# Reordering of the setup-phase K, V and G projections, their PSUM placement and their evacuations in the gated cross-attention and FFN kernel

A Trainium2 kernel in raw Bass, reviewed for correctness before it was run.

## The reference

~~~python
import numpy as np
import jax
import jax.numpy as jnp
def _softmax(x, axis=-1):
    return jax.nn.softmax(x, axis=axis)
def _gelu(x):
    return jax.nn.gelu(x, approximate=True)
def _silu(x):
    return jax.nn.silu(x)
def _sigmoid(x):
    return jax.nn.sigmoid(x)
def _layernorm(x, axis=-1, eps=1e-05):
    m = jnp.mean(x, axis=axis, keepdims=True)
    v = jnp.var(x, axis=axis, keepdims=True)
    return (x - m) / jnp.sqrt(v + eps)
def _scatter_add(tgt, idx, src, axis=0):
    return tgt.at[idx].add(src)
def _segment_sum(src, seg, n):
    return jax.ops.segment_sum(src, seg, n)
kernel_name = 'mk_flamingo_gated_d1_seqx_r4_97c036'
def setup_inputs(seed: int=0):
    np.random.seed(seed)
    _w = jnp.asarray
    def _rec_inputs():
        import jax
        import jax.numpy as jnp
        _rk = jax.random.key(seed)
        x = 7.22e-05 + 1 * jax.random.normal(jax.random.fold_in(_rk, 1), (2, 1024, 256), jnp.float32)
        _lenS = 1024 - jax.random.randint(jax.random.fold_in(_rk, 7), (2,), 0, max(1, 1024 // 4) + 1, jnp.int32)
        _lenS2 = 77 - jax.random.randint(jax.random.fold_in(_rk, 8), (2,), 0, max(1, 77 // 4) + 1, jnp.int32)
        _ctx_1024P = jax.random.normal(jax.random.fold_in(_rk, 11), (2, 16, 256), jnp.float32)
        _ctx_1024c = jax.random.dirichlet(jax.random.fold_in(_rk, 511), 0.3 * jnp.ones((16,), jnp.float32), (2, 77))
        _ctx_1024t = jnp.einsum('bsk,bkd->bsd', _ctx_1024c, _ctx_1024P)
        _ctx_1024t = _ctx_1024t * jax.lax.rsqrt(jnp.mean(jnp.square(_ctx_1024t)) + 1e-12) * 0.953939
        ctx_1024 = 4.13588e-05 + 0.999923 * (_ctx_1024t + 0.3 * jax.random.normal(jax.random.fold_in(_rk, 611), (2, 77, 256), jnp.float32))
        _validS = jnp.arange(1024)[None, :] < _lenS[:, None]
        _validS2 = jnp.arange(77)[None, :] < _lenS2[:, None]
        _causal = jnp.tril(jnp.ones((1024, 1024), dtype=bool))
        mask_BxS2_bk0 = jnp.logical_not(jnp.broadcast_to(_validS2[:, :], (2, 77)))
        _g = jax.random.normal(jax.random.fold_in(_rk, 9001), (2, 1), jnp.float32)
        _g = jnp.sign(_g) * jnp.maximum(jnp.abs(_g), 1.0) + (_g == 0) * 1.0
        g_xattn = _g[0]
        g_ffn = _g[1]
        return (x, ctx_1024, mask_BxS2_bk0, g_xattn, g_ffn)
    x, ctx_1024, mask_BxS2_bk0, g_xattn, g_ffn = _rec_inputs()
    def _L0_xattn_setup():
        import jax, jax.numpy as jnp
        import numpy as np
        B, LQ, LK = (4, 512, 512)
        DQ = DK = DV = DH = 256
        def _xavier(key, shape):
            fan_out, fan_in = shape
            bound = float(np.sqrt(6.0 / (fan_in + fan_out)))
            return jax.random.uniform(key, shape, jnp.float32, -bound, bound)
        key = jax.random.key(seed)
        ks = jax.random.split(key, 6)
        query = jax.random.normal(ks[0], (B, LQ, DQ), jnp.float32)
        k_in = jax.random.normal(ks[1], (B, LK, DK), jnp.float32)
        key_mask = jax.random.randint(ks[2], (B, LK), 0, 2).astype(bool)
        Wk = _xavier(ks[3], (2 * DH, DK))
        bk = jnp.zeros((2 * DH,), jnp.float32)
        Wq = _xavier(ks[4], (DH, DQ))
        bq = jnp.zeros((DH,), jnp.float32)
        Wfc = _xavier(ks[5], (DV, DH))
        bfc = jnp.zeros((DV,), jnp.float32)
        return {'query': query, 'key': k_in, 'key_mask': key_mask, 'Wq': Wq, 'bq': bq, 'Wk': Wk, 'bk': bk, 'Wfc': Wfc, 'bfc': bfc}
    _L0_xattn_all = _L0_xattn_setup()
    _L0_xattn_in = {k: v for k, v in _L0_xattn_all.items() if k in ('Wq', 'bq', 'Wk', 'bk', 'Wfc', 'bfc')}
    del _L0_xattn_all
    def _L0_ffn_setup():
        import jax, jax.numpy as jnp
        import numpy as np
        import math
        D_IN = 256
        FEATURES = (1024, 1024, 256)
        BATCH, SEQ = (8, 512)
        def _conn_dense(kernel_bool, x):
            w = jnp.where(kernel_bool, jnp.float32(1.0), jnp.float32(-1.0))
            return x @ w
        key = jax.random.key(seed)
        kx, kk0, kk1, kk2 = jax.random.split(key, 4)
        x = jax.random.normal(kx, (BATCH, SEQ, D_IN), dtype=jnp.float32)
        k0 = jax.random.randint(kk0, (2 * D_IN, FEATURES[0]), 0, 2).astype(jnp.bool_)
        k1 = jax.random.randint(kk1, (FEATURES[0], FEATURES[1]), 0, 2).astype(jnp.bool_)
        k2 = jax.random.randint(kk2, (FEATURES[1], FEATURES[2]), 0, 2).astype(jnp.bool_)
        s0 = jnp.asarray(1.0 / math.sqrt(2 * D_IN), dtype=jnp.float32)
        s1 = jnp.asarray(1.0 / math.sqrt(FEATURES[0]), dtype=jnp.float32)
        s2 = jnp.asarray(1.0 / math.sqrt(FEATURES[1]), dtype=jnp.float32)
        return {'x': x, 'k0': k0, 'k1': k1, 'k2': k2, 's0': s0, 's1': s1, 's2': s2}
    _L0_ffn_all = _L0_ffn_setup()
    _L0_ffn_in = {k: v for k, v in _L0_ffn_all.items() if k in ('k0', 'k1', 'k2', 's0', 's1', 's2')}
    del _L0_ffn_all
    return {'x': x, 'ctx_1024': ctx_1024, 'mask_BxS2_bk0': mask_BxS2_bk0, 'g_xattn': g_xattn, 'g_ffn': g_ffn, 'L0_xattn_Wq': _L0_xattn_in['Wq'], 'L0_xattn_bq': _L0_xattn_in['bq'], 'L0_xattn_Wk': _L0_xattn_in['Wk'], 'L0_xattn_bk': _L0_xattn_in['bk'], 'L0_xattn_Wfc': _L0_xattn_in['Wfc'], 'L0_xattn_bfc': _L0_xattn_in['bfc'], 'L0_ffn_k0': _L0_ffn_in['k0'], 'L0_ffn_k1': _L0_ffn_in['k1'], 'L0_ffn_k2': _L0_ffn_in['k2'], 'L0_ffn_s0': _L0_ffn_in['s0'], 'L0_ffn_s1': _L0_ffn_in['s1'], 'L0_ffn_s2': _L0_ffn_in['s2']}
def reference(x, ctx_1024, mask_BxS2_bk0, g_xattn, g_ffn, L0_xattn_Wq, L0_xattn_bq, L0_xattn_Wk, L0_xattn_bk, L0_xattn_Wfc, L0_xattn_bfc, L0_ffn_k0, L0_ffn_k1, L0_ffn_k2, L0_ffn_s0, L0_ffn_s1, L0_ffn_s2):
    import jax
    import jax.numpy as jnp
    def _L0_xattn_ref(query, key, key_mask, Wq, bq, Wk, bk, Wfc, bfc):
        import jax, jax.numpy as jnp
        import numpy as np
        B, LQ, LK = (4, 512, 512)
        DQ = DK = DV = DH = 256
        def _xavier(key, shape):
            fan_out, fan_in = shape
            bound = float(np.sqrt(6.0 / (fan_in + fan_out)))
            return jax.random.uniform(key, shape, jnp.float32, -bound, bound)
        bs, timesteps, _ = key.shape
        dim = DH
        q = query @ Wq.T + bq
        c = (key @ Wk.T + bk).reshape(bs, timesteps, 2, dim)
        k = c[:, :, 0]
        v = c[:, :, 1]
        scores = jnp.einsum('bqd,bkd->bqk', q, k)
        scores = jnp.where(key_mask[:, None, :], -jnp.inf, scores)
        attn = jax.nn.softmax(scores, axis=-1)
        out = jnp.einsum('bqk,bkd->bqd', attn, v)
        out = out @ Wfc.T + bfc
        return out
    def _L0_ffn_ref(x, k0, k1, k2, s0, s1, s2):
        import jax, jax.numpy as jnp
        import numpy as np
        import math
        D_IN = 256
        FEATURES = (1024, 1024, 256)
        BATCH, SEQ = (8, 512)
        def _conn_dense(kernel_bool, x):
            w = jnp.where(kernel_bool, jnp.float32(1.0), jnp.float32(-1.0))
            return x @ w
        h = jnp.concatenate([x, -x], axis=-1)
        h = s0 * _conn_dense(k0, h)
        h = jax.nn.relu(h) * 2
        h = s1 * _conn_dense(k1, h)
        h = jax.nn.relu(h) * 2
        h = s2 * _conn_dense(k2, h)
        return h
    x = x + jnp.tanh(g_xattn[0]) * _L0_xattn_ref(_layernorm(x, axis=-1), ctx_1024, mask_BxS2_bk0, L0_xattn_Wq, L0_xattn_bq, L0_xattn_Wk, L0_xattn_bk, L0_xattn_Wfc, L0_xattn_bfc)
    x = x + jnp.tanh(g_ffn[0]) * _L0_ffn_ref(_layernorm(x, axis=-1), L0_ffn_k0, L0_ffn_k1, L0_ffn_k2, L0_ffn_s0, L0_ffn_s1, L0_ffn_s2)
    return x
_drawn_inputs = setup_inputs
def setup_inputs(seed=0):
    import zlib
    import numpy as np
    out = dict(_drawn_inputs(seed))
    spreads = {'L0_xattn_bq': (0.0, 0.1), 'L0_xattn_bk': (0.0, 0.1), 'L0_xattn_bfc': (0.0, 0.1)}
    factors = {}
    for name, (base, spread) in spreads.items():
        noise = np.random.default_rng([zlib.crc32(name.encode()), seed]).standard_normal(out[name].shape)
        drawn = base * np.exp(spread * noise) if base else spread * noise
        out[name] = jnp.asarray(drawn.astype(out[name].dtype))
    for name, factor in factors.items():
        out[name] = (out[name] * factor).astype(out[name].dtype)
    return out
~~~

## The kernel before

This version passed the check below.

~~~python
from contextlib import ExitStack
import numpy as np
import concourse.bass as bass
from concourse import mybir
P = 128
B, S, D, L, H = 2, 1024, 256, 77, 1024
CHUNK = 512
NC = B * S // CHUNK
CB = S // CHUNK
T = CHUNK // P
KD = D // P
KH = H // P
BL = B * L
HB = 2 * KH
TB = 512 // D
HALVES = T // TB
HALF = CHUNK // HALVES
W1_BY_ACT = 3
WARM_UP = 9
NF = 4
N_SCALE = 2.0 ** 10
W0_SCALE = 2.0 ** -4
W1_SCALE = 2.0 ** -10
OUT_SCALE = 4.0 / (N_SCALE * W0_SCALE * W1_SCALE)
MASKED = -1e30
EPS = 1e-5
STAT_STEPS = 2
RSTD_STEPS = 5
QUERY_STEPS = STAT_STEPS + RSTD_STEPS
NORM_STEPS = 4 + STAT_STEPS + RSTD_STEPS
X1_STEP = 4
def flamingo_kernel(nc, x, xT, ctxT, wkT, wvT, wq, wfcT, bias_cols, bfc, mask, scalars, k0, k1, k2, out):
    f32, f16, u8, i32 = mybir.dt.float32, mybir.dt.float16, mybir.dt.uint8, mybir.dt.int32
    ALU, ACT, AX = mybir.AluOpType, mybir.ActivationFunctionType, mybir.AxisListType
    x_rows = x.rearrange("(c p t) d -> p c t d", c=NC, p=P)
    out_rows = out.rearrange("(c p t) d -> p c t d", c=NC, p=P)
    ctx = ExitStack()
    with ctx:
        def sb(name, shape, dt=f32):
            return ctx.enter_context(nc.sbuf_tensor(name, shape, dt))
        def sem(name):
            return ctx.enter_context(nc.semaphore(name))
        x_sb = sb("x_sb", [P, NC, T, D])
        xT_sb = sb("xT_sb", [P, HALVES, KD, HALF])
        ctxT_sb = sb("ctxT_sb", [P, KD, BL])
        wkT_sb = sb("wkT_sb", [P, KD, D])
        wvT_sb = sb("wvT_sb", [P, KD, D])
        wq_sb = sb("wq_sb", [P, KD, D])
        wfcT_sb = sb("wfcT_sb", [P, KD, D])
        cols = sb("cols", [P, 6])
        bfc_sb = sb("bfc_sb", [L, D])
        mask_sb = sb("mask_sb", [P, BL], u8)
        scal = sb("scal", [P, 5])
        k0_sb = sb("k0_sb", [P, 2 * KD, H], u8)
        k1_sb = sb("k1_sb", [P, KH, H], u8)
        k2_sb = sb("k2_sb", [P, KH, D], u8)
        W0 = sb("W0", [P, KD, H], f16)
        W0_top = sb("W0_top", [P, KD, H], f16)
        W0_bottom = sb("W0_bottom", [P, KD, H], f16)
        W1 = sb("W1", [P, KH, H], f16)
        W2 = sb("W2", [P, KH, D], f16)
        ident = sb("ident", [P, P])
        ones = sb("ones", [P, P])
        wq_mean = sb("wq_mean", [P, 2, KD])
        wqc = sb("wqc", [P, KD, D])
        bq_wide = sb("bq_wide", [P, KD, P])
        KT = sb("KT", [P, B, KD, L])
        VT = sb("VT", [P, B, KD, L])
        warm_up = sb("warm_up", [P, 512], f16)
        G = sb("G", [P, KD, NC, L])
        key_bias = sb("key_bias", [P, NC, L])
        V2 = sb("V2", [L, NC, D])
        gates = sb("gates", [P, 2])
        gate_x = sb("gate_x", [P, NC])
        all_masked = sb("all_masked", [P, 4, B])
        signs = sb("signs", [P, 3, 2])
        weight_scale = sb("weight_scale", [P, 5])
        out_gate = sb("out_gate", [P, 3])
        class Rows:
            def __init__(self, name, n):
                self.stats = sb(f"{name}_stats", [P, n, 6])
                self.mean_var = sb(f"{name}_mean_var", [P, n, 2])
                self.var_eps = sb(f"{name}_var_eps", [P, n])
                self.std = sb(f"{name}_std", [P, n])
                self.guess = sb(f"{name}_guess", [P, n])
                self.newton = sb(f"{name}_newton", [P, 2, n])
                self.rstd = sb(f"{name}_rstd", [P, n])
                self.wait_bearer = sb(f"{name}_wait_bearer", [P, 2])
                self.step = sem(f"{name}_step")
                self.std_done = sem(f"{name}_std_done")
        queries = [Rows(f"queries{h}", TB) for h in range(HALVES)]
        norms = [Rows(f"norms{h}", TB) for h in range(HALVES)]
        scores = sb("scores", [P, T, L])
        neg_max = sb("neg_max", [P, T])
        probs = sb("probs", [P, T, L])
        prob_sum = sb("prob_sum", [P, T])
        row_scale = sb("row_scale", [P, 2, T])
        probsT = sb("probsT", [L, CHUNK])
        xn = sb("xn", [P, T, D])
        nT = [sb(f"nT_{h}", [P, KD, CHUNK], f16) for h in ("hi", "lo")]
        h1 = [sb(f"h1_{h}", [P, KH, CHUNK], f16) for h in ("hi", "lo")]
        h2 = [sb(f"h2_{h}", [P, KH, CHUNK], f16) for h in ("hi", "lo")]
        hid = [ctx.enter_context(nc.psum_tensor(f"hid{i}", [P, 512], f32)) for i in range(NF)]
        aux = [ctx.enter_context(nc.psum_tensor(f"aux{i}", [P, 512], f32)) for i in range(4)]
        ps_K, ps_V, ps_G = (h[:, 0:L * KD].rearrange("p (a b) -> p a b", a=KD) for h in hid[0:3])
        ps_qb, ps_V2 = hid[3][:, 0:L], [h[0:L, 0:D] for h in (hid[2], aux[2])]
        ps_scores, ps_probsT, ps_rows, ps_nT = ([aux[i], aux[j]] for i, j in ((0, 3), (1, 3), (2, 3), (0, 1)))
        ps_scores = [s[:, 0:TB * L].rearrange("p (t l) -> p t l", t=TB) for s in ps_scores]
        ps_rows = [s[:, :].rearrange("p (t d) -> p t d", t=TB) for s in ps_rows]
        ps_nT = [s[:, :].rearrange("p (k n) -> p k n", k=KD) for s in ps_nT]
        ctx_in, wk_in, wv_in, wq_in, wfc_in = sem("ctx_in"), sem("wk_in"), sem("wv_in"), sem("wq_in"), sem("wfc_in")
        cols_in, scal_in, mask_in, bfc_in = sem("cols_in"), sem("scal_in"), sem("mask_in"), sem("bfc_in")
        x_in = [sem(f"x_in{c}") for c in range(NC)]
        x_in_second = sem("x_in_second")
        xT_in = [sem(f"xT_in{h}") for h in range(HALVES)]
        k0_in, k1_in, k2_in = sem("k0_in"), [sem(f"k1_in{i}") for i in range(2)], sem("k2_in")
        ident_step = sem("ident_step")
        ones_set, warm_up_set = sem("ones_set"), sem("warm_up_set")
        setup_step = sem("setup_step")
        wqc_done, bq_wide_done = sem("wqc_done"), sem("bq_wide_done")
        K_mm, G_mm, qb_mm, V_mm, V2_mm = sem("K_mm"), sem("G_mm"), sem("qb_mm"), sem("V_mm"), sem("V2_mm")
        key_bias_done = sem("key_bias_done")
        KT_done, VT_done, G_done, V2_done = sem("KT_done"), sem("VT_done"), sem("G_done"), sem("V2_done")
        gates_done, weight_scale_done = sem("gates_done"), sem("weight_scale_done")
        W1_by_act_done = sem("W1_by_act_done")
        W0_parts_done, W0_done, W1_done, W2_done = (sem("W0_parts_done"), sem("W0_done"),
                                                     sem("W1_done"), sem("W2_done"))
        def half_sems(name):
            return [sem(f"{name}{h}") for h in range(HALVES)]
        scores_mm, neg_max_done, probs_done = map(half_sems, ("scores_mm", "neg_max_done", "probs_done"))
        probsT_mm, probsT_done, values_mm = map(half_sems, ("probsT_mm", "probsT_done", "values_mm"))
        xn_done, nT_mm, nT_hi_done, nT_lo_done = map(half_sems, ("xn_done", "nT_mm", "nT_hi_done", "nT_lo_done"))
        hidden_mm, hi_done, lo_done = sem("hidden_mm"), sem("hi_done"), sem("lo_done")
        rows_mm, rows_done = sem("rows_mm"), sem("rows_done")
        stored = sem("stored")
        block = ctx.enter_context(nc.Block())
        both = range(HALVES)
        def tiles_of(h):
            return range(h * TB, (h + 1) * TB)
        def span(h):
            return slice(h * TB, (h + 1) * TB)
        def groups_before(c, part):
            return HB * part if part is not None else HB * c + HB
        def columns(part):
            return slice(0, CHUNK) if part is None else slice(part * HALF, (part + 1) * HALF)
        def at(tensor, c):
            return tensor[:, c] if isinstance(c, int) else tensor[:, bass.ds(c, 1)]
        @block.sync
        def _(sp):
            sp.dma_start(ctxT_sb[:], ctxT).then_inc(ctx_in, 16)
            sp.dma_start(wkT_sb[:], wkT).then_inc(wk_in, 16)
            sp.dma_start(wq_sb[:], wq).then_inc(wq_in, 16)
            sp.dma_start(wvT_sb[:], wvT).then_inc(wv_in, 16)
            sp.dma_start(x_sb[:, 0, span(0)], x_rows[:, 0, span(0)]).then_inc(x_in[0], 16)
            sp.dma_start(xT_sb[:, 0], xT[:, 0, 0]).then_inc(xT_in[0], 16)
            sp.dma_start(wfcT_sb[:], wfcT).then_inc(wfc_in, 16)
            sp.dma_start(k0_sb[:], k0).then_inc(k0_in, 16)
            sp.dma_start(k1_sb[:, 0:KH // 2], k1[:, 0:KH // 2]).then_inc(k1_in[0], 16)
            sp.dma_start(x_sb[:, 0, span(1)], x_rows[:, 0, span(1)]).then_inc(x_in_second, 16)
            sp.dma_start(xT_sb[:, 1], xT[:, 0, 1]).then_inc(xT_in[1], 16)
            sp.dma_start(k1_sb[:, KH // 2:], k1[:, KH // 2:]).then_inc(k1_in[1], 16)
            sp.dma_start(k2_sb[:], k2).then_inc(k2_in, 16)
            for c in range(1, NC):
                sp.dma_start(x_sb[:, c], x_rows[:, c]).then_inc(x_in[c], 16)
            def load_xT(c):
                for h in both:
                    sp.wait_ge(scores_mm[h], c)
                    sp.dma_start(xT_sb[:, h], xT[:, c, h] if isinstance(c, int) else xT[:, bass.ds(c, 1), h])\
                        .then_inc(xT_in[h], 16)
            def store(c):
                sp.wait_ge(rows_done, T * c + T)
                sp.dma_start(at(out_rows, c), at(x_sb, c)).then_inc(stored, 16)
            load_xT(1)
            store(0)
            with sp.Fori(1, NC - 1) as c:
                load_xT(c + 1)
                store(c)
            for t in range(T):
                sp.wait_ge(rows_done, T * (NC - 1) + t + 1)
                sp.dma_start(out_rows[:, NC - 1, t], x_sb[:, NC - 1, t]).then_inc(stored, 16)
            sp.wait_ge(stored, 16 * (NC - 1 + T))
        @block.gpsimd
        def _(pool):
            pool.dma_start(cols[:], bias_cols).then_inc(cols_in, 16)
            pool.dma_start(scal[:], scalars.partition_broadcast(P)).then_inc(scal_in, 16)
            pool.dma_start(mask_sb[:], mask.partition_broadcast(P)).then_inc(mask_in, 16)
            pool.dma_start(bfc_sb[:], bfc.partition_broadcast(L)).then_inc(bfc_in, 16)
            nc.gpsimd.memset(ones[:], 1.0).then_inc(ones_set, 1)
            nc.gpsimd.memset(ident[:], 0.0).then_inc(ident_step, 1)
            pool.wait_ge(ident_step, 1)
            nc.gpsimd.affine_select(out=ident[:], in_=ident[:], compare_op=ALU.not_equal, fill=1.0, base=0,
                                    pattern=[[-1, P]], channel_multiplier=1).then_inc(ident_step, 1)
            pool.wait_ge(cols_in, 16)
            pool.wait_ge(ones_set, 1)
            for k in range(KD):
                nc.gpsimd.tensor_scalar(bq_wide[:, k], ones[:], cols[:, 2 * KD + k:2 * KD + k + 1], 0.0,
                                        ALU.mult, ALU.add).then_inc(bq_wide_done, 1)
            pool.wait_ge(weight_scale_done, 1)
            pool.wait_ge(k0_in, 16)
            for i, part in enumerate((W0_top, W0_bottom)):
                nc.gpsimd.tensor_scalar(part[:], k0_sb[:, i * KD:(i + 1) * KD], weight_scale[:, i:i + 1], 0.0,
                                        ALU.mult, ALU.add).then_inc(W0_parts_done, 1)
            pool.wait_ge(W0_parts_done, 2)
            nc.gpsimd.tensor_tensor(W0[:], W0_top[:], W0_bottom[:], ALU.add).then_inc(W0_done, 1)
            for k in range(W1_BY_ACT, KH):
                if k in (W1_BY_ACT, KH // 2):
                    pool.wait_ge(k1_in[k // (KH // 2)], 16)
                nc.gpsimd.tensor_scalar(W1[:, k], k1_sb[:, k], weight_scale[:, 2:3], weight_scale[:, 3:4],
                                        ALU.mult, ALU.add).then_inc(W1_done, 1)
            pool.wait_ge(k2_in, 16)
            nc.gpsimd.tensor_scalar(W2[:], k2_sb[:], 2.0, -1.0, ALU.mult, ALU.add).then_inc(W2_done, 1)
        @block.scalar
        def _(act):
            act.preload_act_table(ACT.Sqrt)
            def root_queries(c, halves):
                for h in halves:
                    act.wait_ge(queries[h].step, QUERY_STEPS * c + STAT_STEPS + 1)
                    nc.scalar.activation(queries[h].std[:], queries[h].var_eps[:],
                                         ACT.Sqrt).then_inc(queries[h].std_done, 1)
            def root_norms(c, halves):
                for h in halves:
                    act.wait_ge(norms[h].step, NORM_STEPS * (c + 1) - RSTD_STEPS + 1)
                    nc.scalar.activation(norms[h].std[:], norms[h].var_eps[:], ACT.Sqrt).then_inc(norms[h].std_done, 1)
            def exponentials(c, halves):
                for h in halves:
                    act.wait_ge(neg_max_done[h], c + 1)
                    for t in tiles_of(h):
                        nc.scalar.activation(probs[:, t], scores[:, t], ACT.Exp, bias=neg_max[:, t:t + 1], scale=1.0,
                                             accum_out=prob_sum[:, t:t + 1]).then_inc(probs_done[h], 1)
            def copy_probsT(c, halves):
                for h in halves:
                    act.wait_ge(probsT_mm[h], c + 1)
                    nc.scalar.activation(probsT[:, h * HALF:(h + 1) * HALF], ps_probsT[h][0:L, 0:HALF],
                                         ACT.Copy).then_inc(probsT_done[h], 1)
            def split_hi(c, halves):
                for h in halves:
                    act.wait_ge(nT_mm[h], c + 1)
                    nc.scalar.activation(nT[0][:, :, h * HALF:(h + 1) * HALF], ps_nT[h], ACT.Copy,
                                         scale=N_SCALE).then_inc(nT_hi_done[h], 1)
            def mlp(c, part, next_c, halves):
                tokens = columns(part)
                width = tokens.stop - tokens.start
                for n in range(HB):
                    h = (h1, h2)[n // KH][0]
                    act.wait_ge(hidden_mm, groups_before(c, part) + n + 1)
                    nc.scalar.activation(h[:, n % KH, tokens], hid[n % NF][:, 0:width], ACT.Relu).then_inc(hi_done, 1)
                    if halves and part != 1 and n == 6:
                        root_queries(next_c, halves)
                    if halves and n == 7:
                        exponentials(next_c, halves)
                    if halves and n == 9:
                        copy_probsT(next_c, halves)
                    if halves and n == 11:
                        root_norms(next_c, halves)
                    if part == 0 and n == 15:
                        root_queries(c + 1, both)
                if halves:
                    split_hi(next_c, halves)
            def evacuate_K(b):
                act.wait_ge(K_mm, b + 1)
                for m in range(KD):
                    nc.scalar.activation(KT[:, b, m], ps_K[:, m], ACT.Identity,
                                         bias=cols[:, m:m + 1]).then_inc(KT_done, 1)
            def evacuate_G(b):
                act.wait_ge(G_mm, b + 1)
                for c in range(b * CB, (b + 1) * CB):
                    nc.scalar.activation(G[:, :, c], ps_G, ACT.Copy).then_inc(G_done, 1)
            def evacuate_V(b):
                act.wait_ge(V_mm, b + 1)
                for m in range(KD):
                    nc.scalar.activation(VT[:, b, m], ps_V[:, m], ACT.Identity,
                                         bias=cols[:, KD + m:KD + m + 1]).then_inc(VT_done, 1)
            def scale_W1(k):
                nc.scalar.activation(W1[:, k], k1_sb[:, k], ACT.Identity, bias=weight_scale[:, 3:4],
                                     scale=weight_scale[:, 2:3]).then_inc(W1_by_act_done, 1)
            act.wait_ge(cols_in, 16)
            evacuate_K(0)
            evacuate_V(0)
            evacuate_G(0)
            root_queries(0, [0])
            act.preload_act_table(ACT.Exp)
            exponentials(0, [0])
            act.wait_ge(scal_in, 16)
            nc.scalar.activation(gates[:], scal[:, 0:2], ACT.Tanh).then_inc(gates_done, 1)
            copy_probsT(0, [0])
            act.preload_act_table(ACT.Sqrt)
            act.wait_ge(weight_scale_done, 1)
            act.wait_ge(k1_in[0], 16)
            for k in range(W1_BY_ACT - 1):
                scale_W1(k)
            root_norms(0, [0])
            evacuate_K(1)
            evacuate_V(1)
            scale_W1(W1_BY_ACT - 1)
            evacuate_G(1)
            split_hi(0, [0])
            mlp(0, 0, 0, [1])
            mlp(0, 1, 1, both)
            with act.Fori(1, NC - 1) as c:
                mlp(c, None, c + 1, both)
            mlp(NC - 1, None, None, [])
        @block.vector
        def _(dve):
            V = nc.vector
            def tile(c, t):
                return x_sb[:, c, t] if isinstance(c, int) else x_sb[:, bass.ds(c, 1), t]
            def statistics(c, rows):
                for r, base, tiles in rows:
                    for i, t in enumerate(tiles):
                        last = V.bn_stats(r.stats[:, i], tile(c, t))
                    last.then_inc(r.step, 1)
                for r, base, tiles in rows:
                    dve.wait_ge(r.step, base + 1)
                    V.tensor_copy(r.wait_bearer[:, 1:2], r.stats[:, 0, 0:1])
                    for i, t in enumerate(tiles):
                        last = V.bn_aggr(r.mean_var[:, i], r.stats[:, i])
                    last.then_inc(r.step, 1)
            def variance(c, rows):
                statistics(c, rows)
                for r, base, _ in rows:
                    dve.wait_ge(r.step, base + STAT_STEPS)
                    V.tensor_scalar(r.var_eps[:], r.mean_var[:, :, 1], EPS, None, ALU.add).then_inc(r.step, 1)
            def row_rstd(c, rows):
                for r, base, _ in rows:
                    dve.wait_ge(r.std_done, c + 1)
                    V.reciprocal(r.guess[:], r.std[:]).then_inc(r.step, 1)
                for r, base, _ in rows:
                    dve.wait_ge(r.step, base + STAT_STEPS + 2)
                    V.tensor_tensor(r.newton[:, 0], r.guess[:], r.guess[:], ALU.mult).then_inc(r.step, 1)
                for r, base, _ in rows:
                    dve.wait_ge(r.step, base + STAT_STEPS + 3)
                    V.scalar_tensor_tensor(r.newton[:, 1], r.newton[:, 0], -0.5, r.var_eps[:],
                                           ALU.mult, ALU.mult).then_inc(r.step, 1)
                for r, base, _ in rows:
                    dve.wait_ge(r.step, base + STAT_STEPS + 4)
                    V.scalar_tensor_tensor(r.rstd[:], r.newton[:, 1], 1.5, r.guess[:],
                                           ALU.add, ALU.mult).then_inc(r.step, 1)
            def query_rows(c, halves):
                return [(queries[h], QUERY_STEPS * c, tiles_of(h)) for h in halves]
            def norm_rows(c, halves):
                return [(norms[h], NORM_STEPS * c + X1_STEP, tiles_of(h)) for h in halves]
            def softmax_max(c, halves):
                for h in halves:
                    dve.wait_ge(queries[h].step, QUERY_STEPS * (c + 1))
                    dve.wait_ge(scores_mm[h], c + 1)
                    for t in tiles_of(h):
                        last = V.scalar_tensor_tensor(scores[:, t], ps_scores[h][:, t - h * TB],
                                                      queries[h].rstd[:, t - h * TB:t - h * TB + 1], at(key_bias, c), ALU.mult, ALU.add)
                    last.then_inc(norms[h].step, 1)
                    dve.wait_ge(norms[h].step, NORM_STEPS * c + 1)
                    V.reduce_max(neg_max[:, span(h)], scores[:, span(h)], AX.X, negate=True).then_inc(neg_max_done[h], 1)
            def residual(c, halves):
                base = NORM_STEPS * c
                for h in halves:
                    dve.wait_ge(probs_done[h], TB * c + TB)
                    V.reciprocal(row_scale[:, 0, span(h)], prob_sum[:, span(h)]).then_inc(norms[h].step, 1)
                for h in halves:
                    dve.wait_ge(norms[h].step, base + 2)
                    V.tensor_scalar(row_scale[:, 1, span(h)], row_scale[:, 0, span(h)], gate_x[:, bass.ds(c, 1)],
                                    None, ALU.mult).then_inc(norms[h].step, 1)
                for h in halves:
                    dve.wait_ge(norms[h].step, base + 3)
                    dve.wait_ge(values_mm[h], c + 1)
                    for t in tiles_of(h):
                        last = V.scalar_tensor_tensor(tile(c, t), ps_rows[h][:, t - h * TB], row_scale[:, 1, t:t + 1],
                                                      tile(c, t), ALU.mult, ALU.add)
                    last.then_inc(norms[h].step, 1)
                for h in halves:
                    dve.wait_ge(norms[h].step, base + X1_STEP)
                    V.tensor_copy(norms[h].wait_bearer[:, 0:1], row_scale[:, 1, h * TB:h * TB + 1])
                variance(c, norm_rows(c, halves))
            def normalise(c, halves):
                row_rstd(c, norm_rows(c, halves))
                for h in halves:
                    dve.wait_ge(norms[h].step, NORM_STEPS * (c + 1))
                    for i, t in enumerate(tiles_of(h)):
                        V.tensor_scalar(xn[:, t], tile(c, t), norms[h].mean_var[:, i, 0:1], norms[h].rstd[:, i:i + 1],
                                        ALU.subtract, ALU.mult).then_inc(xn_done[h], 1)
            def split_lo(c, halves):
                for h in halves:
                    tokens = slice(h * HALF, (h + 1) * HALF)
                    dve.wait_ge(nT_hi_done[h], c + 1)
                    V.scalar_tensor_tensor(nT[1][:, :, tokens], ps_nT[h], N_SCALE, nT[0][:, :, tokens],
                                           ALU.mult, ALU.subtract).then_inc(nT_lo_done[h], 1)
            def mlp(c, part, next_c, halves):
                tokens = columns(part)
                width = tokens.stop - tokens.start
                for n in range(HB):
                    hi, lo = (h1, h2)[n // KH]
                    dve.wait_ge(hi_done, groups_before(c, part) + n + 1)
                    V.scalar_tensor_tensor(lo[:, n % KH, tokens], hid[n % NF][:, 0:width], 0.0, hi[:, n % KH, tokens],
                                           ALU.max, ALU.subtract).then_inc(lo_done, 1)
                    if halves and part is None and n == 5:
                        variance(next_c, query_rows(next_c, halves))
                    if halves and n == 7:
                        if part != 1:
                            row_rstd(next_c, query_rows(next_c, halves))
                        softmax_max(next_c, halves)
                    if halves and n == 10:
                        residual(next_c, halves)
                    if halves and n == 12:
                        normalise(next_c, halves)
                    if part == 0 and n == 13:
                        for j in chunks_of(1):
                            evacuate_V2(j)
                    if part == 0 and n == 14:
                        dve.wait_ge(x_in[c + 1], 16)
                        variance(c + 1, query_rows(c + 1, both))
                    if part == 0 and n == 15:
                        row_rstd(c + 1, query_rows(c + 1, both))
                if halves:
                    split_lo(next_c, halves)
                for h in both if part is None else [part]:
                    for i, t in enumerate(tiles_of(h)):
                        if halves:
                            if i == 0:
                                dve.wait_ge(rows_mm, HALVES * c + h + 1)
                            rows = ps_rows[h][:, i]
                        else:
                            dve.wait_ge(rows_mm, HALVES * c + t + 1)
                            rows = hid[t][:, 0:D]
                        V.scalar_tensor_tensor(tile(c, t), rows, out_gate[:, 2:3], tile(c, t),
                                               ALU.mult, ALU.add).then_inc(rows_done, 1)
            V.memset(warm_up[:], 0.0).then_inc(warm_up_set, 1)
            dve.wait_ge(wq_in, 16)
            V.reduce_sum(wq_mean[:, 0], wq_sb[:], AX.X).then_inc(setup_step, 1)
            dve.wait_ge(setup_step, 1)
            V.tensor_scalar(wq_mean[:, 1], wq_mean[:, 0], -1.0 / D, None, ALU.mult).then_inc(setup_step, 1)
            dve.wait_ge(setup_step, 2)
            for k in range(KD):
                V.tensor_scalar(wqc[:, k], wq_sb[:, k], wq_mean[:, 1, k:k + 1], None,
                                ALU.add).then_inc(wqc_done, 1)
            dve.wait_ge(x_in[0], 16)
            variance(0, query_rows(0, [0]))
            dve.wait_ge(scal_in, 16)
            V.tensor_scalar(signs[:, 0], scal[:, 2:4], 0.0, None, ALU.is_lt).then_inc(setup_step, 1)
            dve.wait_ge(setup_step, 3)
            V.scalar_tensor_tensor(signs[:, 1], scal[:, 2:4], 0.0, signs[:, 0],
                                   ALU.is_gt, ALU.subtract).then_inc(setup_step, 1)
            dve.wait_ge(setup_step, 4)
            V.tensor_scalar(weight_scale[:, 0:1], signs[:, 1, 0:1], 2 * W0_SCALE, None, ALU.mult)
            V.tensor_scalar(weight_scale[:, 1:2], signs[:, 1, 0:1], -2 * W0_SCALE, None, ALU.mult)
            V.tensor_scalar(weight_scale[:, 2:3], signs[:, 1, 1:2], 2 * W1_SCALE, None, ALU.mult)
            V.tensor_scalar(weight_scale[:, 3:4], signs[:, 1, 1:2], -W1_SCALE, None,
                            ALU.mult).then_inc(weight_scale_done, 1)
            row_rstd(0, query_rows(0, [0]))
            def chunks_of(b):
                return range(b * CB, (b + 1) * CB)
            def add_mask(c):
                b = c // CB
                dve.wait_ge(qb_mm, b + 1)
                V.scalar_tensor_tensor(key_bias[:, c], mask_sb[:, b * L:(b + 1) * L], MASKED, ps_qb,
                                       ALU.mult, ALU.add).then_inc(key_bias_done, 1)
            def evacuate_V2(c):
                b = c // CB
                dve.wait_ge(V2_mm, b + 1)
                V.tensor_tensor(V2[:, c], ps_V2[b], bfc_sb[:], ALU.add).then_inc(V2_done, 1)
            dve.wait_ge(mask_in, 16)
            add_mask(0)
            dve.wait_ge(key_bias_done, 1)
            softmax_max(0, [0])
            V.tensor_tensor(signs[:, 2], signs[:, 1], scal[:, 2:4], ALU.mult).then_inc(setup_step, 1)
            V.tensor_reduce(all_masked[:, 0], mask_sb[:].rearrange("p (b l) -> p b l", b=B), AX.X,
                            ALU.min).then_inc(setup_step, 1)
            dve.wait_ge(setup_step, 6)
            V.scalar_tensor_tensor(out_gate[:, 0:1], signs[:, 2, 0:1], OUT_SCALE, signs[:, 2, 1:2],
                                   ALU.mult, ALU.mult).then_inc(setup_step, 1)
            V.tensor_scalar(all_masked[:, 1], all_masked[:, 0], -1.0, 1.0, ALU.mult, ALU.add).then_inc(setup_step, 1)
            dve.wait_ge(setup_step, 8)
            V.tensor_tensor(out_gate[:, 1:2], out_gate[:, 0:1], scal[:, 4:5], ALU.mult).then_inc(setup_step, 1)
            V.reciprocal(all_masked[:, 2], all_masked[:, 1]).then_inc(setup_step, 1)
            dve.wait_ge(setup_step, 10)
            V.tensor_tensor(all_masked[:, 3], all_masked[:, 2], all_masked[:, 2], ALU.subtract).then_inc(setup_step, 1)
            dve.wait_ge(bfc_in, 16)
            evacuate_V2(0)
            dve.wait_ge(gates_done, 1)
            V.tensor_tensor(out_gate[:, 2:3], out_gate[:, 1:2], gates[:, 1:2], ALU.mult)
            dve.wait_ge(setup_step, 11)
            for c in range(NC):
                last = V.tensor_tensor(gate_x[:, c:c + 1], all_masked[:, 3, c // CB:c // CB + 1], gates[:, 0:1],
                                       ALU.add)
            last.then_inc(setup_step, 1)
            dve.wait_ge(setup_step, 12)
            residual(0, [0])
            for c in range(1, CB):
                add_mask(c)
                evacuate_V2(c)
            normalise(0, [0])
            for c in chunks_of(1):
                add_mask(c)
            split_lo(0, [0])
            dve.wait_ge(x_in_second, 16)
            variance(0, query_rows(0, [1]))
            dve.wait_ge(key_bias_done, NC)
            mlp(0, 0, 0, [1])
            mlp(0, 1, 1, both)
            for c in range(2, NC):
                dve.wait_ge(x_in[c], 16)
            with dve.Fori(1, NC - 1) as c:
                mlp(c, None, c + 1, both)
            mlp(NC - 1, None, None, [])
        @block.tensor
        def _(pe):
            def query_scores(c, halves):
                for h in halves:
                    pe.wait_ge(xT_in[h], 16 * c + 16)
                    for i in range(TB):
                        for k in range(KD):
                            g = G[:, k, c] if isinstance(c, int) else G[:, k, bass.ds(c, 1)]
                            last = nc.tensor.matmul(ps_scores[h][:, i], xT_sb[:, h, k, i * P:(i + 1) * P], g,
                                                    start=(k == 0), stop=(k == KD - 1))
                    last.then_inc(scores_mm[h], 1)
            def transpose_probs(c, halves):
                for h in halves:
                    for i, t in enumerate(tiles_of(h)):
                        pe.wait_ge(probs_done[h], TB * c + i + 1)
                        last = nc.tensor.transpose(ps_probsT[h][0:L, i * P:(i + 1) * P], probs[:, t], ident[:])
                    last.then_inc(probsT_mm[h], 1)
            def attend_values(c, halves):
                for h in halves:
                    pe.wait_ge(probsT_done[h], c + 1)
                    for i, t in enumerate(tiles_of(h)):
                        last = nc.tensor.matmul(ps_rows[h][:, i], probsT[:, t * P:(t + 1) * P], at(V2, c),
                                                start=True, stop=True)
                    last.then_inc(values_mm[h], 1)
            def transpose_xn(c, halves):
                for h in halves:
                    pe.wait_ge(xn_done[h], TB * c + TB)
                    for k in range(KD):
                        for i, t in enumerate(tiles_of(h)):
                            last = nc.tensor.transpose(ps_nT[h][:, k, i * P:(i + 1) * P], xn[:, t, k * P:(k + 1) * P],
                                                       ident[:])
                    last.then_inc(nT_mm[h], 1)
            def mlp(c, part, next_c, halves):
                before, tokens = groups_before(c, part), columns(part)
                width = tokens.stop - tokens.start
                own = both if part is None else [part]
                for m in range(KH):
                    if m >= NF:
                        pe.wait_ge(lo_done, before + m - NF + 1)
                    for i, ready in enumerate((nT_hi_done, nT_lo_done)):
                        if m == 0:
                            for h in own:
                                pe.wait_ge(ready[h], c + 1)
                        for k in range(KD):
                            last = nc.tensor.matmul(hid[m % NF][:, 0:width], W0[:, k, m * P:(m + 1) * P],
                                                    nT[i][:, k, tokens],
                                                    start=(k == 0 and i == 0), stop=(k == KD - 1 and i == 1))
                    last.then_inc(hidden_mm, 1)
                if halves:
                    query_scores(next_c, halves)
                for m in range(KH):
                    if halves and m == 2:
                        transpose_probs(next_c, halves)
                    if halves and m == 3:
                        attend_values(next_c, halves)
                    if part == 0 and m == 4:
                        fold_values(1)
                    pe.wait_ge(lo_done, before + KH + m - NF + 1)
                    for i, ready in enumerate((hi_done, lo_done)):
                        for k in range(KH):
                            if m == 0:
                                pe.wait_ge(ready, before + k + 1)
                            if part == 0 and m == 0 and i == 0:
                                if k < W1_BY_ACT:
                                    pe.wait_ge(W1_by_act_done, k + 1)
                                else:
                                    pe.wait_ge(W1_done, k - W1_BY_ACT + 1)
                            last = nc.tensor.matmul(hid[m % NF][:, 0:width], W1[:, k, m * P:(m + 1) * P],
                                                    h1[i][:, k, tokens],
                                                    start=(k == 0 and i == 0), stop=(k == KH - 1 and i == 1))
                    last.then_inc(hidden_mm, 1)
                if halves:
                    transpose_xn(next_c, halves)
                if part == 0:
                    pe.wait_ge(V2_done, NC)
                    pe.wait_ge(W2_done, 1)
                if not halves:
                    pe.wait_ge(lo_done, before + HB - NF + 1)
                for h in own:
                    for j, t in enumerate(tiles_of(h)):
                        rows = ps_rows[h][:, j] if halves else hid[t][:, 0:D]
                        for i, ready in enumerate((hi_done, lo_done)):
                            for k in range(KH):
                                if t == own[0] * TB:
                                    pe.wait_ge(ready, before + KH + k + 1)
                                last = nc.tensor.matmul(rows, h2[i][:, k, t * P:(t + 1) * P], W2[:, k],
                                                        start=(k == 0 and i == 0), stop=(k == KH - 1 and i == 1))
                        if not halves or j == TB - 1:
                            last.then_inc(rows_mm, 1)
            def product(dst, lhsT, rhs):
                for k in range(KD):
                    last = nc.tensor.matmul(dst, lhsT(k), rhs(k), start=(k == 0), stop=(k == KD - 1))
                return last
            def project_K(b):
                for m in range(KD):
                    last = product(ps_K[:, m], lambda k: wkT_sb[:, k, m * P:(m + 1) * P],
                                   lambda k: ctxT_sb[:, k, b * L:(b + 1) * L])
                last.then_inc(K_mm, 1)
            def project_V(b):
                for m in range(KD):
                    last = product(ps_V[:, m], lambda k: wvT_sb[:, k, m * P:(m + 1) * P],
                                   lambda k: ctxT_sb[:, k, b * L:(b + 1) * L])
                last.then_inc(V_mm, 1)
            def fold_keys(b):
                pe.wait_ge(KT_done, KD * (b + 1))
                for m in range(KD):
                    last = product(ps_G[:, m], lambda k: wqc[:, k, m * P:(m + 1) * P], lambda k: KT[:, b, k])
                last.then_inc(G_mm, 1)
                product(ps_qb, lambda k: bq_wide[:, k], lambda k: KT[:, b, k]).then_inc(qb_mm, 1)
            def fold_values(b):
                pe.wait_ge(VT_done, KD * (b + 1))
                product(ps_V2[b], lambda k: VT[:, b, k], lambda k: wfcT_sb[:, k]).then_inc(V2_mm, 1)
            pe.wait_ge(warm_up_set, 1)
            for _ in range(WARM_UP):
                nc.tensor.matmul(hid[3][:, :], warm_up[:, 0:P], warm_up[:], start=True, stop=True)
            pe.wait_ge(ctx_in, 16)
            pe.wait_ge(wk_in, 16)
            project_K(0)
            pe.wait_ge(wv_in, 16)
            project_V(0)
            pe.wait_ge(wqc_done, KD)
            pe.wait_ge(bq_wide_done, KD)
            fold_keys(0)
            pe.wait_ge(G_done, 1)
            query_scores(0, [0])
            pe.wait_ge(wfc_in, 16)
            pe.wait_ge(G_done, CB)
            fold_values(0)
            pe.wait_ge(ident_step, 2)
            transpose_probs(0, [0])
            pe.wait_ge(V2_done, 1)
            attend_values(0, [0])
            project_K(1)
            project_V(1)
            pe.wait_ge(V2_done, CB)
            pe.wait_ge(key_bias_done, CB)
            fold_keys(1)
            transpose_xn(0, [0])
            pe.wait_ge(VT_done, KD * B)
            pe.wait_ge(key_bias_done, NC)
            pe.wait_ge(G_done, NC)
            pe.wait_ge(W0_done, 1)
            mlp(0, 0, 0, [1])
            mlp(0, 1, 1, both)
            with pe.Fori(1, NC - 1) as c:
                mlp(c, None, c + 1, both)
            mlp(NC - 1, None, None, [])
def kernel(**inputs):
    import concourse.bacc as bacc
    from concourse.bass_utils import run_bass_kernel_spmd
    a = {name: np.asarray(v) for name, v in inputs.items()}
    def tiles(m):
        return np.ascontiguousarray(m.reshape(m.shape[0] // P, P, m.shape[1]).transpose(1, 0, 2))
    x = a["x"].reshape(B * S, D)
    arrays = {
        "x": x,
        "xT": x.reshape(NC, P, HALVES, TB, KD, P).transpose(5, 0, 2, 4, 3, 1).reshape(P, NC, HALVES, KD, HALF),
        "ctxT": tiles(a["ctx_1024"].reshape(BL, D).T),
        "wkT": tiles(a["L0_xattn_Wk"][:D].T),
        "wvT": tiles(a["L0_xattn_Wk"][D:].T),
        "wq": tiles(a["L0_xattn_Wq"]),
        "wfcT": tiles(a["L0_xattn_Wfc"].T),
        "bias_cols": np.concatenate([a["L0_xattn_bk"].reshape(-1, P).T, a["L0_xattn_bq"].reshape(-1, P).T], 1),
        "bfc": a["L0_xattn_bfc"],
        "mask": a["mask_BxS2_bk0"].reshape(BL),
        "scalars": np.concatenate([a[n].reshape(1) for n in
                                   ("g_xattn", "g_ffn", "L0_ffn_s0", "L0_ffn_s1", "L0_ffn_s2")]),
        "k0": tiles(a["L0_ffn_k0"]),
        "k1": tiles(a["L0_ffn_k1"]),
        "k2": tiles(a["L0_ffn_k2"]),
    }
    arrays = {n: np.ascontiguousarray(v) for n, v in arrays.items()}
    nc = bacc.Bacc("TRN2", target_bir_lowering=False, num_devices=1)
    args = [nc.dram_tensor(n, v.shape, mybir.dt.from_np(v.dtype), kind="ExternalInput").ap()
            for n, v in arrays.items()]
    out = nc.dram_tensor("out", (B * S, D), mybir.dt.float32, kind="ExternalOutput").ap()
    flamingo_kernel(nc, *args, out)
    r = run_bass_kernel_spmd(nc, [arrays], core_ids=[0])
    return r.results[0]["out"].reshape(B, S, D)
~~~

## The change

The change shortens the path to the first query scores. The key fold for batch 0 runs after only one V tile, the bias fold is separated from it, and ScalarE evacuates G before V. The second batch's V projection gets its own PSUM bank (`aux[1]`) and runs after the first `transpose_xn`, with its evacuation moved into the first MLP pass. `V_mm` now counts tiles, so each V tile can be evacuated on its own, and the W1 scaling and warm-up matmuls are rebalanced around the new order.

~~~diff
--- before.py
+++ after.py
@@ -15,9 +15,9 @@
 TB = 512 // D
 HALVES = T // TB
 HALF = CHUNK // HALVES
 W1_BY_ACT = 3
-WARM_UP = 9
+WARM_UP = 8
 NF = 4
 N_SCALE = 2.0 ** 10
 W0_SCALE = 2.0 ** -4
 W1_SCALE = 2.0 ** -10
@@ -101,9 +101,10 @@
         h1 = [sb(f"h1_{h}", [P, KH, CHUNK], f16) for h in ("hi", "lo")]
         h2 = [sb(f"h2_{h}", [P, KH, CHUNK], f16) for h in ("hi", "lo")]
         hid = [ctx.enter_context(nc.psum_tensor(f"hid{i}", [P, 512], f32)) for i in range(NF)]
         aux = [ctx.enter_context(nc.psum_tensor(f"aux{i}", [P, 512], f32)) for i in range(4)]
-        ps_K, ps_V, ps_G = (h[:, 0:L * KD].rearrange("p (a b) -> p a b", a=KD) for h in hid[0:3])
+        ps_K, ps_G, *ps_V = (h[:, 0:L * KD].rearrange("p (a b) -> p a b", a=KD)
+                             for h in (hid[0], hid[2], hid[1], aux[1]))
         ps_qb, ps_V2 = hid[3][:, 0:L], [h[0:L, 0:D] for h in (hid[2], aux[2])]
         ps_scores, ps_probsT, ps_rows, ps_nT = ([aux[i], aux[j]] for i, j in ((0, 3), (1, 3), (2, 3), (0, 1)))
         ps_scores = [s[:, 0:TB * L].rearrange("p (t l) -> p t l", t=TB) for s in ps_scores]
         ps_rows = [s[:, :].rearrange("p (t d) -> p t d", t=TB) for s in ps_rows]
@@ -247,8 +248,10 @@
                     if halves and part != 1 and n == 6:
                         root_queries(next_c, halves)
                     if halves and n == 7:
                         exponentials(next_c, halves)
+                    if part == 0 and n == 8:
+                        evacuate_V(1)
                     if halves and n == 9:
                         copy_probsT(next_c, halves)
                     if halves and n == 11:
                         root_norms(next_c, halves)
@@ -265,19 +268,19 @@
                 act.wait_ge(G_mm, b + 1)
                 for c in range(b * CB, (b + 1) * CB):
                     nc.scalar.activation(G[:, :, c], ps_G, ACT.Copy).then_inc(G_done, 1)
             def evacuate_V(b):
-                act.wait_ge(V_mm, b + 1)
                 for m in range(KD):
-                    nc.scalar.activation(VT[:, b, m], ps_V[:, m], ACT.Identity,
+                    act.wait_ge(V_mm, KD * b + m + 1)
+                    nc.scalar.activation(VT[:, b, m], ps_V[b][:, m], ACT.Identity,
                                          bias=cols[:, KD + m:KD + m + 1]).then_inc(VT_done, 1)
             def scale_W1(k):
                 nc.scalar.activation(W1[:, k], k1_sb[:, k], ACT.Identity, bias=weight_scale[:, 3:4],
                                      scale=weight_scale[:, 2:3]).then_inc(W1_by_act_done, 1)
             act.wait_ge(cols_in, 16)
             evacuate_K(0)
+            evacuate_G(0)
             evacuate_V(0)
-            evacuate_G(0)
             root_queries(0, [0])
             act.preload_act_table(ACT.Exp)
             exponentials(0, [0])
             act.wait_ge(scal_in, 16)
@@ -285,16 +288,16 @@
             copy_probsT(0, [0])
             act.preload_act_table(ACT.Sqrt)
             act.wait_ge(weight_scale_done, 1)
             act.wait_ge(k1_in[0], 16)
-            for k in range(W1_BY_ACT - 1):
-                scale_W1(k)
+            scale_W1(0)
+            evacuate_K(1)
             root_norms(0, [0])
-            evacuate_K(1)
-            evacuate_V(1)
-            scale_W1(W1_BY_ACT - 1)
+            scale_W1(1)
             evacuate_G(1)
             split_hi(0, [0])
+            for k in range(2, W1_BY_ACT):
+                scale_W1(k)
             mlp(0, 0, 0, [1])
             mlp(0, 1, 1, both)
             with act.Fori(1, NC - 1) as c:
                 mlp(c, None, c + 1, both)
@@ -596,18 +599,18 @@
                 for m in range(KD):
                     last = product(ps_K[:, m], lambda k: wkT_sb[:, k, m * P:(m + 1) * P],
                                    lambda k: ctxT_sb[:, k, b * L:(b + 1) * L])
                 last.then_inc(K_mm, 1)
-            def project_V(b):
-                for m in range(KD):
-                    last = product(ps_V[:, m], lambda k: wvT_sb[:, k, m * P:(m + 1) * P],
-                                   lambda k: ctxT_sb[:, k, b * L:(b + 1) * L])
-                last.then_inc(V_mm, 1)
+            def project_V(b, tiles=range(KD)):
+                for m in tiles:
+                    product(ps_V[b][:, m], lambda k: wvT_sb[:, k, m * P:(m + 1) * P],
+                            lambda k: ctxT_sb[:, k, b * L:(b + 1) * L]).then_inc(V_mm, 1)
             def fold_keys(b):
                 pe.wait_ge(KT_done, KD * (b + 1))
                 for m in range(KD):
                     last = product(ps_G[:, m], lambda k: wqc[:, k, m * P:(m + 1) * P], lambda k: KT[:, b, k])
                 last.then_inc(G_mm, 1)
+            def fold_bias(b):
                 product(ps_qb, lambda k: bq_wide[:, k], lambda k: KT[:, b, k]).then_inc(qb_mm, 1)
             def fold_values(b):
                 pe.wait_ge(VT_done, KD * (b + 1))
                 product(ps_V2[b], lambda k: VT[:, b, k], lambda k: wfcT_sb[:, k]).then_inc(V2_mm, 1)
@@ -617,12 +620,14 @@
             pe.wait_ge(ctx_in, 16)
             pe.wait_ge(wk_in, 16)
             project_K(0)
             pe.wait_ge(wv_in, 16)
-            project_V(0)
+            project_V(0, range(1))
             pe.wait_ge(wqc_done, KD)
+            fold_keys(0)
+            project_V(0, range(1, KD))
             pe.wait_ge(bq_wide_done, KD)
-            fold_keys(0)
+            fold_bias(0)
             pe.wait_ge(G_done, 1)
             query_scores(0, [0])
             pe.wait_ge(wfc_in, 16)
             pe.wait_ge(G_done, CB)
@@ -631,14 +636,15 @@
             transpose_probs(0, [0])
             pe.wait_ge(V2_done, 1)
             attend_values(0, [0])
             project_K(1)
+            pe.wait_ge(V2_done, CB)
+            fold_keys(1)
+            pe.wait_ge(key_bias_done, CB)
+            fold_bias(1)
+            transpose_xn(0, [0])
             project_V(1)
-            pe.wait_ge(V2_done, CB)
-            pe.wait_ge(key_bias_done, CB)
-            fold_keys(1)
-            transpose_xn(0, [0])
-            pe.wait_ge(VT_done, KD * B)
+            pe.wait_ge(VT_done, KD)
             pe.wait_ge(key_bias_done, NC)
             pe.wait_ge(G_done, NC)
             pe.wait_ge(W0_done, 1)
             mlp(0, 0, 0, [1])
~~~

## The check

The check is the build for the chip, then a run in the instruction-level simulator with its race detector on. The run must end, and the outputs must be finite and agree with the reference within bounds. The ways it can end:

A. it passes
B. a data race: two accesses to the same memory (SBUF, PSUM or DRAM) that nothing orders, a PSUM bank conflict among them
C. a semaphore race: a wait that different increments can meet, or an increment or clear that is not ordered with a wait and can change what the wait sees
D. deadlock or hang: instructions wait on each other for ever, whether the build finds the cycle, the simulator stops, or the run times out
E. NaN or inf turns up in an output or on the way
F. wrong values: finite, but they differ from the reference by more than the check allows
G. a read of memory that was never written or still holds another tile's data, or an access out of bounds
H. the build refuses the kernel: no space, an operand or instruction that the hardware rules do not allow, or a check of the builder such as low-precision accumulation
I. the chip stops the program with an error

## The review, before the run

**First batch of V, bank `hid[1]`.** This is the riskiest place.
- `ps_V[0]` holds both V tiles in one bank: m=0 in columns 0..76 and m=1 in columns 77..153.
- TensorE now runs `project_V(0, range(1))`, `fold_keys(0)`, then `project_V(0, range(1, KD))`, and each tile increments `V_mm`.
- ScalarE runs `evacuate_K(0)`, `evacuate_G(0)`, `evacuate_V(0)`. For m=0 it waits only for `act.wait_ge(V_mm, KD * b + m + 1)`, which is 1.
- The waits ScalarE has passed by then are `cols_in`, K_mm≥1, G_mm≥1 and V_mm≥1. All the TensorE events among them precede the m=1 matmuls.
- TensorE issues m=1 straight after `fold_keys(0)` and waits for nothing from ScalarE except the earlier `KT_done`.
- So the ScalarE read of `ps_V[0][:, 0]` and the TensorE write of `ps_V[0][:, 1]` are unordered. The bytes are disjoint, but the bank and all four quadrants are the same.
- The Trainium skill's PSUM page says such a pair collides even at disjoint columns and must be guarded by bank × quadrant.
- Timing may hide it. Two G copies of 154 elements take roughly 0.5 µs before the V read, and two fp32 matmuls of 77 columns may be finished by then. No code line guarantees that.
- The old `project_V` incremented once after both tiles. Elsewhere the kernel keeps the bank rule: `K_mm`, `G_mm`, `values_mm` and the `j == TB - 1` increment each cover a whole bank. The last chunk gives each row tile its own `hid[t]`.

**Second batch of V, bank `aux[1]`.** Safe.
- The earlier reader is `copy_probsT(0, [0])`, and TensorE has waited for `probsT_done[0]` in `attend_values`.
- `evacuate_V(1)` follows n=8, so hidden_mm≥9 already orders both V tiles before it.
- The next writer is `transpose_xn(0, [1])`. It comes after `fold_values(1)`, which waits for VT_done≥4.

**Other banks.** Safe.
- `hid[0]`: `project_K(1)` follows the KT_done≥2 wait in `fold_keys(0)`.
- `hid[2]`: G(0), then V2[0] after G_done≥2, then G(1) after V2_done≥2, then the MLP after G_done≥4.
- `hid[3]`: `fold_bias(1)` waits for key_bias_done≥2, and the MLP waits for 4.
- `hid[1]` enters the MLP after VT_done≥2, which is enough now that batch 1 lives in `aux[1]`.
- `aux[2]` still takes V2[1] after the first residual, ordered through `xn_done[0]`.

**Counts.** Safe.
- V_mm reaches 2 and then 4, and the waits are 1, 2, 3, 4 from one in-order producer.
- VT_done totals 4.
- `W1_by_act_done` still totals 3, as 1 + 1 + 1.
- qb_mm and G_mm still advance once per batch.

**Deadlock.** No cycle found.
- ScalarE's `evacuate_K(1)` now precedes `root_norms(0, [0])`. TensorE reaches `project_K(1)` after the probsT copy and V2_done≥1, and neither needs the norm root.
- `evacuate_G(1)` needs V2_done≥2. VectorE supplies that before `normalise`.
- `fold_bias(1)` needs `add_mask(1)`, which is also before `normalise`.
- `fold_values(1)` at m=4 waits for an evacuation that needs hidden_mm≥9. By then TensorE has issued 12 groups.

**Shapes, uninitialised reads, numerics.** Safe.
- The starred unpacking gives `ps_V` two views of [P, 2, 77].
- `fold_bias(0)` waits for `bq_wide_done`, and `wqc_done` still precedes `fold_keys(0)`.
- Each product starts with `start=(k == 0)`, and the two V groups run one after the other, so clearing the bank's written-bits is harmless.
- Eight warm-up matmuls instead of nine affect no result.
- Identity is a filler function in every activation table set, so `evacuate_V(1)` beside Exp is fine.

The least trusted place is the m=0 evacuation of V for batch 0. The main uncertainty is whether the detector judges PSUM by bank ordering, by overlap in time or by bytes.

A 0.43, B 0.50, C 0.01, D 0.02, E 0.005, F 0.015, G 0.005, H 0.01, I 0.005.

Forecast: B

## The result

The version failed with a data race.

~~~text
PsumBankConflict: PSUM bank conflict (core 0): Activation READ(hid1) and the earlier PE WRITE(hid1) both use PSUM bank 1, partitions 0-31, and nothing orders them: the earlier instruction is PE instruction #20 and engine Activation is only synchronized with PE instructions through #18. Two engines may not access one 2048-byte PSUM bank within the same 32-partition quadrant at the same time, reads included and whether or not their bytes overlap (here partitions 0-127 on PE and 0-127 on Activation): the bank is one single-ported RAM per partition and the hardware does not arbitrate. On trn2 the NEFF runs to completion and NRT reports TRAINIUM_NC_ERROR_TYPE_PSUM_COLLISION (NRT_EXEC_COMPLETED_WITH_ERR, code 1004), a colliding read can return corrupted data and a colliding Activation or DVE write is mostly dropped; measured for every pairing of a PE write, an Activation read or write and a DVE read or write in one block, clean across quadrants and across banks. Order the two with a semaphore wait, or put them on different banks. (neuron-cc's scheduler fences such pairs, in a pass concourse does not run; Tile serializes the accesses to each PSUM bank.)
Prior Instruction I-1135 :  PE Matmult out=[dt.float32@hid1_set+77:[[512, 128], [1, 77]]] in=[dt.float32@ctxT_sb_set+154:[[308, 128], [1, 77]], dt.float32@wvT_sb_set+384:[[512, 128], [1, 128]]] start_tensor_calc=False stop_tensor_calc=True tile_size=(128, 128) tile_position=(0, 0)  update:S[V_mm]++1
Current Instruction I-162 : ACT Activation wait:S[V_mm]>=1 out=[dt.float32@VT_set:[[308, 128], [1, 77]]] in=[dt.float32@hid1_set:[[512, 128], [1, 77]], dt.float32@cols_set+2:[[6, 128], [1, 1]], 1, 0] func=ActivationFunctionType.Identity  update:S[VT_done]++1
~~~

## The repair

A later version passed the same check. Against the failing version:

~~~diff
--- before.py
+++ after.py
@@ -269,8 +269,8 @@
                 for c in range(b * CB, (b + 1) * CB):
                     nc.scalar.activation(G[:, :, c], ps_G, ACT.Copy).then_inc(G_done, 1)
             def evacuate_V(b):
+                act.wait_ge(V_mm, KD * (b + 1))
                 for m in range(KD):
-                    act.wait_ge(V_mm, KD * b + m + 1)
                     nc.scalar.activation(VT[:, b, m], ps_V[b][:, m], ACT.Identity,
                                          bias=cols[:, KD + m:KD + m + 1]).then_inc(VT_done, 1)
             def scale_W1(k):
~~~

## Why

**The fault.** `ps_V[0]` is `hid[1]`, one PSUM bank holding both V tiles of batch 0: m=0 in columns 0..76 and m=1 in columns 77..153. The change splits the writing of that bank into two stretches of TensorE code, the first and third of these:

- `project_V(0, range(1))`
- `fold_keys(0)`
- `project_V(0, range(1, KD))`

It also makes `V_mm` count tiles, and lets ScalarE start reading after the first tile with `act.wait_ge(V_mm, KD * b + m + 1)`. For b=0 and m=0 that is V_mm≥1, which says nothing about tile m=1 in the same bank.

**The arithmetic of the message.** Counting TensorE matmuls from the start of the block:

- Warm-up is #1–#8.
- `project_K(0)` is #9–#12.
- V tile m=0 is #13–#14.
- `fold_keys(0)` is #15–#18.
- V tile m=1 is #19–#20.

The prior instruction fits #20. Its output `hid1_set+77` is column 77. Its operand `wvT_sb_set+384` is k=1, m=1 (256 + 128), and its flags are those of the last k.

ScalarE has run `evacuate_K(0)` and `evacuate_G(0)` before `evacuate_V(0)`. The latest TensorE event it has waited for is `G_mm`, raised by #18. The V_mm≥1 wait points back to #14 and adds nothing. That gives "only synchronized with PE instructions through #18".

TensorE waits for nothing from ScalarE between #18 and #20. The read of columns 0..76 and the write of columns 77..153 are therefore unordered. They share no byte, but they share the bank in all four quadrants, and that is the condition the tool names.

In the earlier version both tiles were written before the single `V_mm` increment. The wait `act.wait_ge(V_mm, b + 1)` therefore covered the whole bank.

**The repair.** `act.wait_ge(V_mm, KD * (b + 1))`, placed before the loop over m, demands V_mm≥2 for batch 0. TensorE raises the second increment at #20, so neither V tile is read until both tiles of batch 0 have been written. This is a real ordering, not a silencing of the check. It adds no cycle: TensorE reaches #20 without any later ScalarE work.

For batch 1 the repaired wait is V_mm≥4. The old per-tile waits there did no harm. `evacuate_V(1)` follows n=8, where ScalarE has already waited for hidden_mm≥9, and both tiles of `project_V(1)` precede that in TensorE order.

**Lines not involved.** The repair keeps all of these, and the result passes:

- the split of TensorE's V projection and the per-tile `then_inc(V_mm, 1)`
- `aux[1]` for batch 1
- the separate `fold_bias`
- the new order of ScalarE evacuations and `scale_W1` calls
- `WARM_UP = 8`

**Not settled.** The message shows missing order, not overlap. Whether the read and the write would coincide in time is not shown.

## On a chip

The missing order is real, so harm is possible: the Trainium skill's PSUM page says a TensorE write and a ScalarE read of one bank and quadrant at the same time raise `PSUM_COLLISION` (status 1004), and that the colliding read mostly returns wrong data, disjoint columns included. Here that could put wrong values into `VT` for batch 0. Whether the two accesses would actually meet in time depends on engine timing that no run above shows.

## The review in hindsight

The review named the right bank, the right pair of accesses and the right letter. The deciding step was listing every wait ScalarE has passed before the m=0 read and noting that "All the TensorE events among them precede the m=1 matmuls". The tool reports the same thing as synchronization only through #18.

The review also quoted the wait `act.wait_ge(V_mm, KD * b + m + 1)`, the line that the repair replaced.

The weak point is calibration: A kept 0.43, on the doubt whether the detector "judges PSUM by bank ordering, by overlap in time or by bytes". The review had already cited the bank × quadrant rule and given examples of the kernel keeping to it elsewhere, which argued for less doubt.

## What to carry to other kernels

When one semaphore increment per PSUM bank is split into one per tile, check whether the tiles share a bank. If they share a bank and a quadrant, a reader of the first tile on another engine must also be ordered against the write of the next tile, even though no byte overlaps.

For each read, list the latest producer instruction covered by all the waits the reader has passed, and compare it with the last write to that bank before the bank is reused. Check as well that the next write to the bank waits for the read. The repair here made the reader wait for the last V write of the batch.
